# Two-layer cross-attention with self-attention, state-space scan and routed experts

A Trainium2 kernel in raw Bass, and a series of changes to it. Each change is traced through the code, then its result is given.

Sixteen rounds, two layers of eight batches, attend from 64 queries in 16 heads to 1601 context keys, walked in 13 key tiles. In each step the tensor engine writes scores into two PSUM banks, the scalar engine takes exponentials into a four-slot ring `p32`, and `weigh` accumulates the weighted values in `pvb`. Around these, K, N, V, P and T units prepare keys, values and score maxima for the current and coming rounds, while `events` spreads the query, self-attention, feed-forward and state-space work over the steps; the expert stage follows the last round. Each engine runs its own program, and counted semaphores order them. Several SBUF tensors are freed and their bytes reused, so some waits guard addresses and not only values.

## The inputs

The reference program's inputs, by name, type and shape:

~~~text
x: float32 [8, 64, 256]
ctx_1024: float32 [8, 1601, 256]
L0_xattn_Wq: float32 [256, 256]
L0_xattn_Wk: float32 [256, 256]
L0_xattn_Wv: float32 [256, 256]
L0_xattn_Wo: float32 [256, 256]
L0_attn_Wq: float32 [256, 256]
L0_attn_Wk: float32 [256, 256]
L0_attn_Wv: float32 [256, 256]
L0_attn_Wo: float32 [256, 256]
L0_attn_bo: float32 [256]
L0_ffn_Wg: float32 [256, 256]
L0_ffn_bg: float32 [256]
L0_ffn_We: float32 [8, 256, 256]
L0_ffn_be: float32 [8, 256]
L1_xattn_Wq: float32 [256, 256]
L1_xattn_bq: float32 [256]
L1_xattn_Wk: float32 [256, 256]
L1_xattn_bk: float32 [256]
L1_xattn_Wv: float32 [256, 256]
L1_xattn_bv: float32 [256]
L1_xattn_Wo: float32 [256, 256]
L1_xattn_bo: float32 [256]
L1_attn_A: float32 [64, 64]
L1_attn_B: float32 [64, 256]
L1_attn_C: float32 [256, 64]
L1_attn_gamma: float32 [256]
L1_attn_beta: float32 [256]
L1_ffn_router_gate: float32 [8, 256]
L1_ffn_w_gate: float32 [8, 1024, 256]
L1_ffn_router_up: float32 [8, 256]
L1_ffn_w_up: float32 [8, 1024, 256]
L1_ffn_router_down: float32 [8, 1024]
L1_ffn_w_down: float32 [8, 256, 1024]
~~~

## The kernel

This version passes the check below. Parts that the changes do not touch are left out, as marked.

~~~python
from contextlib import ExitStack
import concourse.bass as bass
import numpy as np
from concourse import mybir
F32 = mybir.dt.float32
F16 = mybir.dt.float16
U32 = mybir.dt.uint32
ALU = mybir.AluOpType
ACT = mybir.ActivationFunctionType
AX = mybir.AxisListType
P = 128
D = 256
KC = D // P
B = 8
G = 2 * B
NQ = 64
T = B * NQ
TT = T // P
H = 16
DH = D // H
NP = H // 2
S = 1601
KT = -(-S // P)
HALF = (S + 1) // 2
E = 8
FI = 1024
IT = FI // P
N = 64
BANK = 512
STACK = 96
VW = DH + 1
GROUPS = H // 4
W_SCALE = 256.0
M_SCALE = 64.0
LN_EPS = 1e-5
F32_MAX = 3.4028234663852886e38
CLAMP = 1e6
HALVES = [(0, HALF), (HALF, S - HALF)]
TILE_ROWS = [min(P, S - P * k) for k in range(KT)]
QUARTERS = [(0, HALF - HALF // 2), (HALF - HALF // 2, HALF // 2), (HALF, HALF // 2), (HALF + HALF // 2, HALF // 2)]
QW = QUARTERS[0][1]
V_TILES = [range(2 * v, min(2 * v + 2, KT)) for v in range((KT + 1) // 2)]
K_UNITS, V_UNITS = 8, len(V_TILES)
PROLOGUE_UNITS = ("K0 K1 K2 K3 Q K4 K5 K6 P0 P1 K7 P2 P3 V0 P4 P5 V1 P6 P7 P8 P9 P10 P11 P12 P13 P14 P15 T "
                  "N0 N1 N2 N3").split()
STEP_UNITS = {0: ["V2", "P0", "S", "W"],
              1: ["S", "P1", "V3", "P2", "W"],
              2: ["S", "V4", "P3", "W"],
              3: ["S", "V5", "P4", "W"],
              4: ["S", "O", "K4", "P5", "W"],
              5: ["V6", "S", "K5", "P6", "W"],
              6: ["S", "P7", "K6", "P8", "W"],
              7: ["S", "K7", "P9", "W"],
              8: ["S", "V0", "P10", "W"],
              9: ["S", "V1", "P11", "W"],
              10: ["S", "N0", "P12", "W"],
              11: ["S", "P13", "N1", "P14", "W"],
              12: ["S", "P15", "N2", "W", "T", "N3"]}
OWN_UNITS = ("V2", "V3", "V4", "V5", "V6")
CTX_STEPS = {4: 0, 6: 1, 8: 2, 10: 3}
LAG = 3
PRING = 4
MID_START = 6
MID = {0: ["out"], 1: ["a_norm"], 2: ["a_turn"], 3: ["a_v"], 4: ["a_qk"], 5: ["a_e"], 6: ["a_p"], 7: ["a_w"],
       8: ["a_z"], 9: ["a_x"], 10: ["f_norm"], 13: ["f_turn"], 14: ["f_gate"], 15: ["f_pick"], 16: ["f_0"],
       17: ["f_1"], 18: ["f_2"], 19: ["f_3"], 20: ["f_end"], 21: ["q_norm"], 22: ["q_turn"], 23: ["q_make"],
       24: ["q_store"]}
SSM = {0: ["out"], 1: ["s_norm"], 2: ["s_turn"], 3: ["s_u"], 4: ["s_0"], 5: ["s_1"], 6: ["s_2"], 7: ["s_3"],
       8: ["s_4"], 9: ["s_5"], 10: ["s_y"], 11: ["g_stats"], 12: ["g_norm"], 13: ["g_clean"], 14: ["m_stats"],
       15: ["m_norm"], 16: ["m_turn"], 17: ["r_logits"], 18: ["r_pick"]}
QUERIES = ["q_stats", "q_norm", "q_turn", "q_make", "q_store"]
FIRST = {(0, 0): 1, (1, 0): 2, (1, 6): 3}
STAGE_JOBS = 8
STAGE_AT = {(0, 4): 1, (0, 5): 2, (0, 7): 3, (0, 9): 4, (0, 12): 5, (1, 4): 6, (1, 10): 7}
POWERS_AT = {(0, 6): 0, (0, 8): 1, (0, 10): 2, (0, 11): 3, (1, 5): 4}
SPLIT_AT = {(G - 1, 9): 0, (G - 1, 11): 1}
def events(g, k):
    at = KT * g + k
    found = []
    for start, t in FIRST.items():
        n = at - KT * start[0] - start[1]
        if 0 <= n < len(QUERIES):
            found.append((QUERIES[n], 0, t))
    if (g, k) in STAGE_AT:
        found.append(("stage", 0, STAGE_AT[g, k]))
    if (g, k) in POWERS_AT:
        found.append(("power", 0, POWERS_AT[g, k]))
    for t in range(TT):
        found += [(name, int(name[0] == "q"), t) for name in MID.get(at - KT * (2 * t + 2) - MID_START, [])]
    for t in range(TT - 1):
        found += [(name, 1, t) for name in SSM.get(at - KT * (B + 2 * t + 2) - MID_START, [])]
    if (g, k) in SPLIT_AT:
        found.append(("w", 1, SPLIT_AT[g, k]))
    return found
LAST = [(name, 1, TT - 1) for n in sorted(SSM) for name in SSM[n]]
def round_of(name, g):
    return g + (0 if name in OWN_UNITS else {"O": -1, "N": 2}.get(name[0], 1))
def has_unit(name, g):
    return name in ("S", "W") or 0 <= round_of(name, g) < G
# ... lines 100 to 152 left out
BEFORE = users_before()
def pairs_and_quarter(i):
    return (2 * (i // 4), i % 4) if i < NP else (NP // 2 + 2 * (i % 2), (i - NP) // 2)
def ctx_slot(n):
    return n % 4 if n < 2 * 4 else n % 2
# ... lines 158 to 161 left out
def build(nc, d, out):
    with ExitStack() as ctx:
        def sb(stack, name, shape, dt=F32):
            return stack.enter_context(nc.sbuf_tensor(name, shape, dt))
        sems = {}
        def sem(name):
            if name not in sems:
                sems[name] = ctx.enter_context(nc.semaphore(name))
            return sems[name]
# ... lines 171 to 200 left out
        SM_EVEN, SM_IOTA, SM_MIX = 0, 2, 10
# ... lines 202 to 247 left out
        a_s = sb(ctx, "a_s", [P, 4])
        with ExitStack() as s:
            c32b = sb(s, "c32b", [P, 2, HALF])
        with ExitStack() as s:
            stage1 = sb(s, "stage1", [P, KC * 2 * D])
        stage = [stage0, stage1]
        aw = sb(ctx, "aw", [P, 4, KC, D])
        wg = sb(ctx, "wg", [P, KC, D])
        with ExitStack() as s:
            wh = sb(s, "wh", [P, 2, KC * E * P], F16)
            wl = sb(s, "wl", [P, 2, KC * E * P], F16)
        fwh = sb(ctx, "fwh", [P, KC, E * D], F16)
        fwl = sb(ctx, "fwl", [P, KC, E * D], F16)
        with ExitStack() as s:
            xm = sb(s, "xm", [P, TT, D])
        c32a = sb(ctx, "c32a", [P, 2, HALF])
        with ExitStack() as s:
            w32 = sb(s, "w32", [P, 3, KC * E * P])
        ks = [sb(ctx, "ks0", [P, NP, S], F16)]
        with ExitStack() as s:
            xch = [sb(s, f"xch{r}", [P, E, KC, T], F16) for r in range(2)]
            xcl = [sb(s, f"xcl{r}", [P, E, KC, T], F16) for r in range(2)]
            xc = sb(s, "xc", [P, 2, TT, D])
            ih = sb(s, "ih", [P, IT, T], F16)
            il = sb(s, "il", [P, IT, T], F16)
            i32 = sb(s, "i32", [P, 2, T])
            sg = sb(s, "sg", [P, 3, T])
            ldT = sb(s, "ldT", [E, T])
        ks.append(sb(ctx, "ks1", [P, NP, S], F16))
        c32 = [c32a[:, 0, :], c32a[:, 1, :], c32b[:, 0, :], c32b[:, 1, :]]
        ch = [sb(ctx, f"ch{i}", [P, KC, S], F16) for i in range(2)]
        cl = [sb(ctx, f"cl{i}", [P, KC, S], F16) for i in range(2)]
        kh = sb(ctx, "kh", [P, 2, S], F16)
        kl = sb(ctx, "kl", [P, 2, S], F16)
        k32 = sb(ctx, "k32", [P, 2, QW])
        v = sb(ctx, "v", [P, KT, H, VW])
        p32 = sb(ctx, "p32", [P, PRING, H * NQ])
        qcur = [sb(ctx, f"qcur{i}", [STACK + 1, NP, P], F16) for i in range(2)]
        qbcur = [sb(ctx, f"qbcur{i}", [P, 2, P], F16) for i in range(2)]
        mpart = sb(ctx, "mpart", [P, NP, 4])
        m32 = sb(ctx, "m32", [P, NP])
# ... lines 289 to 291 left out
        ps = ctx.enter_context(nc.psum_tensor("ps", [P, 8, BANK], F32))
# ... lines 293 to 300 left out
        def _(sp):
            def load(dst, src, name):
                sp.dma_start(dst, src).then_inc(sem(name), 16)
            def load_ctx(n):
                b, (k0, w), kc = n // 4, HALVES[n % 4 // 2], n % 2
                if ctx_last(n) is not None:
                    sp.wait_ge(sem("clo_done"), ctx_last(n) + 1)
                load(c32[ctx_slot(n)][:, 0:w], d["ctxT"][b, :, kc, k0:k0 + w], f"ctx_in{ctx_slot(n)}")
            def load_stage(z):
# ... lines 310 to 320 left out
            def restack(r, mt):
                sp.wait_ge(sem("klo_done"), K_UNITS * r + 4 * mt + 4)
                need(sp, "main_mm", 2 * KT * (r - 1) if r > 1 else 0)
                for j in range(4):
                    rr, pair = slice(32 * j, 32 * j + 32), 4 * mt + j
                    load(ks[r % 2][0:32, pair, :], kh[rr, mt, :], f"stacked{mt}")
                    load(ks[r % 2][32:64, pair, :], kl[rr, mt, :], f"stacked{mt}")
                    load(ks[r % 2][64:96, pair, :], kh[rr, mt, :], f"stacked{mt}")
            def load_queries(r):
                layer, b = r // B, r % B
                sp.wait_ge(sem("q_out"), 32 * (TT * layer + b // 2 + 1))
                need(sp, "main_mm", 2 * KT * (r - 1) if r > 1 else 0)
                for row, part in ((0, 0), (32, 0), (64, 1)):
                    for mt in range(2):
                        load(qcur[r % 2][row:row + 32, 4 * mt:4 * mt + 4, :],
                             d["qscratch"][layer, part, :, mt, b, :].rearrange("(j r) c -> r j c", j=4), "qcur_in")
            def load_high_queries(r):
                layer, b = r // B, r % B
                sp.wait_ge(sem("q_out"), 32 * (TT * layer + b // 2 + 1))
                need(sp, "p_mm", 2 * NP * (r - 1) if r > 1 else 0)
                load(qbcur[r % 2][:, :, :], d["qscratch"][layer, 0, :, :, b, :], f"qbcur_in{r % 2}")
            def store_queries(layer, t):
                sp.wait_ge(sem("qb_ready"), TT * layer + t + 1)
                for part, q in enumerate((qbh, qbl)):
                    load(d["qscratch"][layer, part, :, :, 2 * t:2 * t + 2, :],
                         q[:, :, :, :, :].rearrange("p m b h q -> p m b (h q)"), "q_out")
            def store_parts(b):
                sp.wait_ge(sem("clo_done"), 4 * b + 4)
                for part, c in enumerate((ch, cl)):
                    load(d["cparts"][b, part], c[b % 2][:, :, :], f"parts_stored{b % 2}")
            def load_parts(r, h):
                u, b, (k0, w) = r % 2, r - B, HALVES[h]
                sp.wait_ge(sem(f"parts_stored{b % 2}"), 32 * (b // 2 + 1))
                sp.wait_ge(sem(f"parts_stored{u}"), 32 * (B // 2))
                sp.wait_ge(sem("v_mm"), V_UNITS * (r - 2) + (4 if h == 0 else V_UNITS))
                need(sp, f"parts_in{h}", 32 * b)
                for part, c in enumerate((ch, cl)):
                    load(c[u][:, :, k0:k0 + w], d["cparts"][b, part, :, :, k0:k0 + w], f"parts_in{h}")
            def event(name, layer, t):
                if name == "q_store":
                    store_queries(layer, t)
                elif name == "a_v":
                    sp.wait_ge(sem("a_v"), t + 1)
                    for n in range(2):
                        load(d["scratch"][2 * t + n].rearrange("h s c -> s h c"),
                             a_v[NQ * n:NQ * n + NQ, :].rearrange("s (h c) -> s h c", h=H), "scratch_out")
                elif name == "a_qk":
                    sp.wait_ge(sem("scratch_out"), 32 * (t + 1))
                    load(a_w[:, :], d["scratch"].rearrange("b h (q s) c -> (b h q) (s c)", q=4)[P * t:P * t + P, :],
                         "a_w_in")
            load(x[:, :, :], d["x"], "x_in")
            load_stage(0)
            for n in range(8):
                load_ctx(n)
            load(ks[0][STACK:STACK + 1, :, :], d["ones"], "ones_in")
            load(ks[1][STACK:STACK + 1, :, :], d["ones"], "ones_in")
            store_queries(0, 0)
            for r in range(2):
                load_high_queries(r)
                load_queries(r)
            restack(0, 0)
            restack(0, 1)
            for b in range(2):
                store_parts(b)
            load_ctx(8)
            load_ctx(9)
            sp.wait_ge(sem("clo_done"), 8)
            load_stage(1)
            load_stage(2)
            load(wg[:, :, :], d["wg"], "wg_in")
            for g in range(G):
                for k in range(KT):
                    if k == 1 and g + 1 < G:
                        restack(g + 1, 0)
                        if g:
                            load_queries(g + 1)
                    if k == 8 and g + 1 < G:
                        restack(g + 1, 1)
                        if g + 2 < G:
                            load_high_queries(g + 2)
                    if k in (5, 7) and g + 2 < B:
                        load_ctx(4 * (g + 2) + k // 2)
# ... lines 403 to 408 left out
                    for name, layer, t in events(g, k):
                        event(name, layer, t)
                        if name == "stage" and t + 2 < STAGE_JOBS:
                            load_stage(t + 2)
                    if (g, k) == (2, 0):
                        sp.wait_ge(sem("stage_lo"), STAGE_JOBS)
                        load(aw[:, :, :, :], d["aw"], "aw_in")
                        sp.wait_ge(sem("q_mm"), TT)
                        load(wq[:, :, :], d["wq"][1], "wq1_in")
                    if (g, k) == (B, 8):
                        sp.wait_ge(sem("xo_mm"), TT)
                        load(wo[:, :, :], d["wo"][1], "wo1_in")
                    if (g, k) == (B + 3, 0):
                        sp.wait_ge(sem("f_m"), TT)
                        load(rows[:, 0:2, :], d["rows"][:, 4:6, :], "gamma_in")
                    if (g, k) == (G - 1, 1):
                        sp.wait_ge(sem("main_mm"), 2 * KT * (G - 1))
                        for w in range(3):
                            load(w32[:, w, :], d["wgu"][w], f"w_in{w}")
            for w in range(3, 2 * IT):
                sp.wait_ge(sem("wlo_done"), w - 2)
                load(w32[:, w % 3, :], d["wgu"][w], f"w_in{w % 3}")
            for e in range(E):
                w = 2 * IT + e
                sp.wait_ge(sem("wlo_done"), w - 2)
                load(w32[:, w % 3, :], d["wd"][e], f"w_in{w % 3}")
            sp.wait_ge(sem("x_final"), 1)
            load(out, x[:, :, :], "out_done")
            sp.wait_ge(sem("out_done"), 16)
        @block.gpsimd
        def _(pool):
            def load(dst, src, name):
                pool.dma_start(dst, src).then_inc(sem(name), 16)
# ... lines 442 to 444 left out
            def klo(r, ku):
                mt, (k0, w) = ku // 4, QUARTERS[ku % 4]
                pool.wait_ge(sem("khi_done"), K_UNITS * r + ku + 1)
                nc.gpsimd.tensor_tensor(kl[:, mt, k0:k0 + w], k32[:, ku % 2, 0:w], kh[:, mt, k0:k0 + w],
                                        ALU.subtract).then_inc(sem("klo_done"), 1)
            def event(name, layer, t):
                if name == "q_stats":
                    inverse_root(t)
                elif name in ("out", "a_x", "f_end", "g_stats", "m_stats"):
                    to = {"out": "s_" if layer else "a_", "a_x": "f_", "f_end": "q_", "g_stats": "g_",
                          "m_stats": "m_"}[name]
                    inverse_root(stats_index(to, 1, t))
            nc.gpsimd.memset(half[:, :], -0.5).then_inc(sem("half_ready"), 1)
            load(small[:, :], d["small"], "const_in")
            load(bias[:, :, :], d["bias"], "const_in")
            load(rows[:, :, :], d["rows"][:, 0:4, :], "const_in")
            load(sel[:, :], d["sel"], "const_in")
            load(wq[:, :, :], d["wq"][0], "wq0_in")
            load(wo[:, :, :], d["wo"][0], "wo0_in")
            load(am[:, 0, :, :], d["am"], "am_in")
            load(bT[:, :, :], d["bT"], "ssm_in")
            load(cT[:, :], d["cT"], "ssm_in")
            load(rw[:, :, :, :], d["rw"], "rw_in")
            load(rdw[:, :, :], d["rdw"], "rw_in")
            pool.wait_ge(sem("half_ready"), 1)
            inverse_root(0)
            nc.gpsimd.memset(v[:, :, :, DH:VW], 1.0).then_inc(sem("v_ones"), 1)
# ... lines 472 to 475 left out
            for g in range(G):
                for k in range(KT):
                    for name in STEP_UNITS[k]:
                        if name[0] in "KN" and has_unit(name, g):
# ... lines 480 to 489 left out
        def _(pe):
            def mm(o, lhsT, rhs, start, stop, shared=False):
                return nc.tensor.matmul(o, lhsT, rhs, start=start, stop=stop, skip_group_check=shared)
# ... lines 493 to 511 left out
            def v_unit(r, vu, o):
                layer, u = r // B, r % 2
                input_ready(r, int(P * (V_TILES[vu][-1] + 1) > HALF))
                for i, kt in enumerate(V_TILES[vu]):
                    n = TILE_ROWS[kt]
                    for kc in range(KC):
                        for m, (c, w) in enumerate(((ch, wvh), (ch, wvl), (cl, wvh))):
                            last = mm(o[0:n, D * i:D * i + D], c[u][:, kc, P * kt:P * kt + n], w[layer][:, kc, :],
                                      kc == 0 and m == 0, kc == KC - 1 and m == 2)
                last.then_inc(sem("v_mm"), 1)
            def p_unit(r, i, o):
                j0, quarter = pairs_and_quarter(i)
                k0, w = QUARTERS[quarter]
                mt = j0 // 4
                if i == 0:
                    pe.wait_ge(sem(f"qbcur_in{r % 2}"), 16 * (r // 2 + 1))
                pe.wait_ge(sem("khi_done"), K_UNITS * r + 4 * mt + quarter + 1)
                for n in range(2):
                    rr = slice(32 * (j0 % 4 + n), 32 * (j0 % 4 + n) + 32)
                    last = mm(o[:, BANK * n:BANK * n + w], qbcur[r % 2][rr, mt, :], kh[rr, mt, k0:k0 + w], True, True)
                last.then_inc(sem("p_mm"), 1)
            def t_unit(r, o):
                pe.wait_ge(sem("m_ready"), r + 1)
                for j in range(NP):
                    last = mm(o[0:1, P * j:P * j + P], m16[:, j:j + 1], ident16[:, :], True, True)
                last.then_inc(sem("t_mm"), 1)
            def o_unit(r):
                pe.wait_ge(sem("o_copied"), r + 1)
                mm(mid[:, 0:GROUPS * NQ], sel[:, :], osum[:, :, :].rearrange("p g q -> p (g q)"), True,
                   True).then_inc(sem("o_mm"), 1)
            def run_unit(name, r, prologue=False):
                room(name, r)
                letter, i = name[0], int(name[1:] or 0)
                o = None if letter == "O" else slot[place(name, prologue)]
                if letter in "KN":
                    k_unit(r, i, o)
                elif letter == "V":
                    v_unit(r, i, o)
                elif letter == "P":
                    p_unit(r, i, o)
                elif letter == "T":
                    t_unit(r, o)
                else:
                    o_unit(r)
            def scores(g, k):
                n, u = TILE_ROWS[k], g % 2
                if k == 0:
                    pe.wait_ge(sem("qcur_in"), 16 * 6 * (g + 1))
                    pe.wait_ge(sem("row_done"), g + 1)
                    for mt in range(2):
                        pe.wait_ge(sem(f"stacked{mt}"), 16 * 12 * (g + 1))
                for hb in range(2):
                    need(pe, "exp_done", 2 * KT * g + 2 * k - 1 + hb)
                    for jj in range(4):
                        j = 4 * hb + jj
                        last = mm(ps[0:n, hb, P * jj:P * jj + P], ks[u][0:STACK + 1, j, P * k:P * k + n], qcur[u][:, j, :],
                                  True, True)
                    last.then_inc(sem("main_mm"), 1)
            def weigh(g, k):
                n, buf = TILE_ROWS[k], (KT * g + k) % PRING
                if k == 0:
                    need(pe, "o_copied", g)
                if k % 2 == 0:
                    pe.wait_ge(sem("v_done"), V_UNITS * g + k // 2 + 1)
                pe.wait_ge(sem("exp_done"), 2 * KT * g + 2 * k + 2)
                for gr in range(GROUPS):
                    for c in range(4):
                        h = 4 * gr + c
                        last = mm(pvb[32 * c:32 * c + VW, gr, :], v[0:n, k, h, :], p32[0:n, buf, NQ * h:NQ * h + NQ],
                                  k == 0 and gr == 0, k == KT - 1, True)
                last.then_inc(sem("pv_mm"), 1)
            def project(o, lhsT, rhs):
                for kc in range(KC):
                    last = mm(o, lhsT[kc], rhs[kc], kc == 0, kc == KC - 1)
                return last
            def event(name, layer, t):
                if not event_read_by(name, layer, t):
                    return
# ... lines 590 to 604 left out
                elif name == "q_make":
                    pe.wait_ge(sem(f"wq{layer}_in"), 16)
                    pe.wait_ge(sem("xnT_ready"), turn_index(name, layer, t) + 1)
                    for mt in range(2):
                        last = project(mid[:, P * mt:P * mt + P], [wq[:, kc, P * mt:P * mt + P] for kc in range(KC)], xT)
                    last.then_inc(sem("q_mm"), 1)
                elif name == "power":
# ... lines 612 to 615 left out
                    mm(mid[0:N, 0:N], am[:, t, 1, :], am[:, t, 0, :], True, True)
                    mm(mid[0:N, N:2 * N], am[:, t, 0, :], am[:, t, 1, :], True, True).then_inc(sem("am_mm"), 1)
                elif name == "a_v":
                    pe.wait_ge(sem("aw_in"), 16)
# ... lines 620 to 639 left out
                elif name == "a_x":
                    mm(mid[:, D:2 * D], a_m[:, :], a_z[:, :], True, True).then_inc(sem("a_x_mm"), 1)
                elif name == "f_gate":
                    pe.wait_ge(sem("wg_in"), 16)
# ... lines 644 to 659 left out
                elif name == "s_y":
                    mm(mid[:, 0:D], st_s[:, :, :].rearrange("n b q -> n (b q)"), cT[:, :], True,
                       True).then_inc(sem("y_mm"), 1)
                elif name[:2] == "s_":
                    i = int(name[2:])
                    mm(mid[0:N, 0:2 * (NQ - (1 << i))], am[:, i, 1, :], st_s[:, :, 0:NQ - (1 << i)], True,
                       True).then_inc(sem("scan_mm"), 1)
                elif name == "r_logits":
                    pe.wait_ge(sem("rw_in"), 32)
                    project(mid[:, 0:2 * E], xT, [rw[:, kc, :, :].rearrange("p r e -> p (r e)") for kc in range(KC)])\
                        .then_inc(sem("r_mm"), 1)
            pe.wait_ge(sem("ident_in"), 16)
            pe.wait_ge(sem("const_ready"), 1)
            pe.wait_ge(sem("const_in"), 64)
            for name in PROLOGUE_UNITS:
                if name == "Q":
                    event("q_turn", 0, 0)
                    event("q_make", 0, 0)
                else:
                    run_unit(name, int(name[0] == "N"), True)
            pe.wait_ge(sem("ones_in"), 32)
            pe.wait_ge(sem("pv_clear"), 1)
            for g in range(G):
                for k in range(KT):
                    for name in STEP_UNITS[k]:
                        if not has_unit(name, g):
                            continue
                        if name == "S":
                            scores(g, k)
                        elif name == "W" and k >= LAG:
                            weigh(g, k - LAG)
                        elif name == "W":
                            if g:
                                weigh(g - 1, KT + k - LAG)
                        else:
                            run_unit(name, round_of(name, g))
                    for name, layer, t in events(g, k):
                        event(name, layer, t)
            for k in range(KT - LAG, KT):
                weigh(G - 1, k)
            run_unit("O", G - 1)
            for name, layer, t in LAST:
                event(name, layer, t)
            def scaled_transposes(i):
                pe.wait_ge(sem(f"xc_ready{i % 2}"), i // 2 + 1)
                if i >= 2:
                    pe.wait_ge(sem("xcl_ready"), i - 1)
                for t in range(TT):
                    for kc in range(KC):
# ... lines 709 to 758 left out
        def _(act):
            def split_stage(z):
                act.wait_ge(sem(f"stage_in{z % 2}"), 16 * (z // 2 + 1) if z < 6 else 16 * 5)
                s = stage[z % 2]
                if z < 2:
                    w = s[:, :].rearrange("p (k w c) -> p k w c", k=KC, w=2)
                    nc.scalar.activation(wkh[z][:, :, :], w[:, :, 0, :], ACT.Copy, scale=W_SCALE)
                    ins = nc.scalar.activation(wvh[z][:, :, :], w[:, :, 1, :], ACT.Copy, scale=W_SCALE)
                elif z < 6:
                    ins = nc.scalar.activation(fwh[:, (z - 2) // 2, 1024 * (z % 2):1024 * (z % 2) + 1024], s[:, :],
                                               ACT.Copy, scale=W_SCALE)
                else:
                    act.wait_ge(sem("fb_clear"), 1)
                    for r in (slice(64, 65), slice(96, 97)):
                        ins = nc.scalar.activation(fb[r, 1024 * (z % 2):1024 * (z % 2) + 1024], s[r, :], ACT.Copy,
                                                   scale=W_SCALE)
                ins.then_inc(sem("stage_hi"), 1)
            def split_ctx(n):
                g, i, s = n // 4, n % 4, ctx_slot(n)
                h, kc, u = i // 2, i % 2, g % 2
                k0, w = HALVES[h]
                act.wait_ge(sem(f"ctx_in{s}"), 16 * ctx_loads(n))
                need(act, "v_mm", V_UNITS * (g - 2) + (4 if h == 0 else V_UNITS))
                need(act, f"parts_stored{u}", 32 * (g // 2))
                nc.scalar.activation(ch[u][:, kc, k0:k0 + w], c32[s][:, 0:w], ACT.Copy).then_inc(sem("chi_done"), 1)
            def after_unit(name, r, prologue=False):
                letter, i, layer = name[0], int(name[1:] or 0), r // B
                o = None if letter == "O" else slot[place(name, prologue)]
                if letter in "KN":
                    mt, (k0, w) = i // 4, QUARTERS[i % 4]
                    act.wait_ge(sem("k_mm"), K_UNITS * r + i + 1)
                    need(act, "klo_done", K_UNITS * r + i - 1)
                    need(act, f"stacked{mt}", 16 * 12 * r)
                    how = dict(scale=1 / W_SCALE)
                    func = ACT.Copy
                    if layer:
                        func, how["bias"] = ACT.Identity, bias[:, 1, mt:mt + 1]
                    nc.scalar.activation(k32[:, i % 2, 0:w], o[:, 0:w], func, **how).then_inc(sem("k32_done"), 1)
                    nc.scalar.activation(kh[:, mt, k0:k0 + w], o[:, 0:w], func, **how).then_inc(sem("khi_done"), 1)
                elif letter == "V" and layer == 0:
                    kts = V_TILES[i]
                    n = TILE_ROWS[kts[0]]
                    act.wait_ge(sem("v_mm"), V_UNITS * r + i + 1)
                    need(act, "pv_mm", KT * (r - 1) + kts[-1] + 1)
                    nc.scalar.activation(v[0:n, kts[0]:kts[-1] + 1, :, 0:DH],
                                         o[0:n, 0:D * len(kts)].rearrange("p (k h d) -> p k h d", h=H, d=DH),
                                         ACT.Copy, scale=1 / W_SCALE).then_inc(sem("v_done"), 1)
                elif letter == "T":
                    act.wait_ge(sem("t_mm"), r + 1)
                    need(act, "main_mm", 2 * KT * (r - 1))
                    nc.scalar.activation(qcur[r % 2][STACK:STACK + 1, :, :],
                                         o[0:1, :].rearrange("p (j q) -> p j q", j=NP), ACT.Copy, scale=-1.0)\
                       .then_inc(sem("row_done"), 1)
            def exps(g, k):
                n, step = TILE_ROWS[k], KT * g + k
                need(act, "pv_mm", step - PRING + 1)
                for hb in range(2):
                    act.wait_ge(sem("main_mm"), 2 * step + hb + 1)
                    nc.scalar.activation(p32[0:n, step % PRING, BANK * hb:BANK * hb + BANK], ps[0:n, hb, :],
                                         ACT.Exp, scale=DH ** -0.5).then_inc(sem("exp_done"), 1)
            def split_w(w):
# ... lines 820 to 826 left out
                nc.scalar.activation(wh[:, w % 2, :], w32[:, w % 3, :], ACT.Copy, scale=W_SCALE)\
                   .then_inc(sem("whi_done"), 1)
            def event(name, layer, t):
                if name.endswith("_turn"):
                    m = turn_index(name, layer, t)
# ... lines 832 to 886 left out
                    act.wait_ge(sem("y_mm"), t + 1)
                    nc.scalar.activation(g_a[:, :], mid[:, 0:D], ACT.Gelu).then_inc(sem("gelu"), 1)
                elif name == "r_logits":
                    act.wait_ge(sem("r_top"), t + 1)
                    nc.scalar.activation(pr[:, t:2 * TT:TT, 1:2], prt[:, t:2 * TT:TT, 1:2], ACT.Exp)\
                       .then_inc(sem("r_exp"), 1)
                elif name == "w":
                    split_w(t)
            act.dma_start(ident[:, :], d["ident"]).then_inc(sem("ident_in"), 16)
            split_stage(0)
            for n in range(4):
                split_ctx(n)
            for name in PROLOGUE_UNITS:
                if name == "Q":
                    event("q_turn", 0, 0)
                    for n in range(4, 8):
                        split_ctx(n)
                    event("q_make", 0, 0)
                    continue
                after_unit(name, int(name[0] == "N"), True)
            act.wait_ge(sem("const_in"), 64)
            for g in range(G):
                for k in range(KT):
                    for name in STEP_UNITS[k]:
                        if name == "S":
                            exps(g, k)
                        elif name != "W" and has_unit(name, g):
                            after_unit(name, round_of(name, g))
                    if k in CTX_STEPS and g + 2 < B:
                        split_ctx(4 * (g + 2) + CTX_STEPS[k])
                    for name, layer, t in events(g, k):
                        event(name, layer, t)
            for name, layer, t in LAST:
                event(name, layer, t)
            def inner(it):
                act.wait_ge(sem("gu_mm"), 2 * it + 1)
# ... lines 923 to 958 left out
        def _(dve):
# ... lines 960 to 968 left out
            def norm(i, dst, src):
                dve.wait_ge(sem("rstd_ready"), i + 1)
                return nc.vector.tensor_scalar(dst, src, mv[:, 0:1], rstd[:, 0:1], ALU.subtract, ALU.mult)
            def split_stage(z):
                dve.wait_ge(sem("stage_hi"), z + 1)
                s = stage[z % 2]
                if z < 2:
                    w = s[:, :].rearrange("p (k w c) -> p k w c", k=KC, w=2)
                    for n, (hi, lo) in enumerate(((wkh, wkl), (wvh, wvl))):
                        ins = nc.vector.scalar_tensor_tensor(lo[z][:, :, :], w[:, :, n, :], W_SCALE, hi[z][:, :, :],
                                                             ALU.mult, ALU.subtract)
                else:
                    c = slice(1024 * (z % 2), 1024 * (z % 2) + 1024)
                    if z < 6:
                        hi, lo, s = fwh[:, (z - 2) // 2, c], fwl[:, (z - 2) // 2, c], s[:, :]
                    else:
                        hi, lo, s = fb[96:97, c], fb[96:97, c], s[96:97, :]
                    ins = nc.vector.scalar_tensor_tensor(lo, s, W_SCALE, hi, ALU.mult, ALU.subtract)
                ins.then_inc(sem("stage_lo"), 1)
            def split_ctx(n):
                g, i, s = n // 4, n % 4, ctx_slot(n)
                h, kc, u = i // 2, i % 2, g % 2
                k0, w = HALVES[h]
                dve.wait_ge(sem("chi_done"), n + 1)
                nc.vector.tensor_tensor(cl[u][:, kc, k0:k0 + w], c32[s][:, 0:w], ch[u][:, kc, k0:k0 + w],
                                        ALU.subtract).then_inc(sem("clo_done"), 1)
            def after_unit(name, r, prologue=False):
                letter, i, layer = name[0], int(name[1:] or 0), r // B
                o = None if letter == "O" else slot[place(name, prologue)]
                if letter == "V" and layer == 1:
                    kts = V_TILES[i]
                    n = TILE_ROWS[kts[0]]
                    dve.wait_ge(sem("v_mm"), V_UNITS * r + i + 1)
                    need(dve, "pv_mm", KT * (r - 1) + kts[-1] + 1)
                    nc.vector.scalar_tensor_tensor(
                        v[0:n, kts[0]:kts[-1] + 1, :, 0:DH],
                        o[0:n, 0:D * len(kts)].rearrange("p (k h d) -> p k h d", h=H, d=DH), 1 / W_SCALE,
                        rows[0:n, 3, :].rearrange("p (h d) -> p h d", h=H).unsqueeze(1)
                        .broadcast_to([n, len(kts), H, DH]), ALU.mult, ALU.add).then_inc(sem("v_done"), 1)
                elif letter == "O":
                    divide(r, 0)
                elif letter == "P":
                    j0, quarter = pairs_and_quarter(i)
                    w = QUARTERS[quarter][1]
                    dve.wait_ge(sem("p_mm"), 2 * NP * r + i + 1)
                    if i == 0:
                        need(dve, "m32_done", r)
                    nc.vector.reduce_max(mpart[:, j0:j0 + 2, quarter],
                                         o.rearrange("p (b c) -> p b c", b=2)[:, :, 0:w],
                                         AX.X).then_inc(sem("max_done"), 1)
                elif letter == "T":
                    dve.wait_ge(sem("max_done"), 2 * NP * (r + 1))
                    need(dve, "m_ready", r)
                    nc.vector.reduce_max(m32[:, :], mpart[:, :, :], AX.X).then_inc(sem("m32_done"), 1)
                    dve.wait_ge(sem("m32_done"), r + 1)
                    need(dve, "t_mm", r)
                    nc.vector.tensor_scalar(m16[:, :], m32[:, :], 1 / M_SCALE, None, ALU.mult)\
                      .then_inc(sem("m_ready"), 1)
            def divide(r, half):
                two = slice(2 * half, 2 * half + 2)
                dve.wait_ge(sem("o_mm"), r + 1)
                need(dve, "xo_mm", r // 2)
                nc.vector.reciprocal(rinv[:, two, :], mid[:, 2 * NQ * half:2 * NQ * half + 2 * NQ]
                                     .rearrange("p (g q) -> p g q", g=2)).then_inc(sem(f"o_inverse{half}"), 1)
                dve.wait_ge(sem(f"o_inverse{half}"), r + 1)
                nc.vector.tensor_tensor(oT[:, two, NQ * (r % 2):NQ * (r % 2) + NQ], osum[:, two, :],
                                        rinv[:, two, :], ALU.mult).then_inc(sem("oT_done"), 1)
            def take_sums(r):
                dve.wait_ge(sem("pv_mm"), KT * (r + 1))
                need(dve, "oT_done", 2 * r)
                nc.vector.tensor_copy(osum[:, :, :], pvb).then_inc(sem("o_copied"), 1)
# ... lines 1040 to 1066 left out
            def add_expert_pair(t, i):
                for n in range(2):
# ... lines 1069 to 1071 left out
                    nc.vector.tensor_tensor(x[:, t, :], x[:, t, :], f_y[:, q % 4, :], ALU.add).then_inc(sem("f_add"), 1)
            def event(name, layer, t):
                xt = x[:, t % TT, :]
                if name == "out":
# ... lines 1076 to 1084 left out
                elif name == "m_norm":
                    norm(stats_index(name, layer, t), xm[:, t, :], xt).then_inc(sem("xn_ready"), 1)
                elif name == "stage":
                    split_stage(t)
# ... lines 1089 to 1144 left out
                elif name == "q_store":
# ... lines 1146 to 1150 left out
                    for dst, src in ((qbh, qh), (qbl, ql)):
                        for side in range(2):
                            ins = nc.vector.tensor_scalar(dst[:, :, :, side, :],
                                                          src[:, :, :].rearrange("p m (b q) -> p m b q", b=2),
                                                          small[:, SM_EVEN + side:SM_EVEN + side + 1], None, ALU.mult)
                    ins.then_inc(sem("qb_ready"), 1)
                elif name in ("s_0", "s_1", "s_2", "s_3", "s_4", "s_5"):
                    i = int(name[2])
# ... lines 1159 to 1185 left out
                    nc.vector.tensor_copy(lgm[:, t:2 * TT:TT, :], mid[:, 0:2 * E].rearrange("p (r e) -> p r e", r=2))\
                      .then_inc(sem("lgm_in"), 1)
                    dve.wait_ge(sem("lgm_in"), t + 1)
                    leading_two(slice(t, 2 * TT, TT), t)
                elif name == "r_pick":
                    combine(slice(t, 2 * TT, TT), t)
            dve.wait_ge(sem("x_in"), 16)
            event("q_stats", 0, 0)
            event("q_norm", 0, 0)
            dve.wait_ge(sem("ident_in"), 16)
            nc.vector.tensor_copy(ident16[:, :], ident[:, :]).then_inc(sem("const_ready"), 1)
            split_stage(0)
            dve.wait_ge(sem("const_in"), 64)
            for n in range(4):
                split_ctx(n)
            nc.vector.memset(fb[64:97, :], 0.0).then_inc(sem("fb_clear"), 1)
            nc.vector.memset(ones16[64:97, :], 1.0).then_inc(sem("ones16"), 1)
            dve.wait_ge(sem("v_ones"), 1)
            for name in PROLOGUE_UNITS:
                if name == "Q":
                    event("q_store", 0, 0)
                    continue
                after_unit(name, int(name[0] == "N"), True)
                if name == "K3":
                    for n in range(4, 8):
                        split_ctx(n)
            dve.wait_ge(sem("max_done"), 2 * NP)
            nc.vector.memset(pvb, 0.0).then_inc(sem("pv_clear"), 1)
            for g in range(G):
                for k in range(KT):
                    for name in STEP_UNITS[k]:
                        if name == "S":
                            if k == LAG and g:
                                take_sums(g - 1)
                            if k == LAG + 2 and g:
                                divide(g - 1, 1)
                        elif name != "W" and has_unit(name, g):
                            after_unit(name, round_of(name, g))
                    if k in CTX_STEPS and g + 2 < B:
                        split_ctx(4 * (g + 2) + CTX_STEPS[k])
                    for name, layer, t in events(g, k):
                        event(name, layer, t)
            take_sums(G - 1)
            divide(G - 1, 0)
            divide(G - 1, 1)
            for name, layer, t in LAST:
                event(name, layer, t)
            def scale_tokens(i):
                r, e = i // E, i % E
# ... lines 1235 to 1327 left out
def kernel(**inputs):
# ... lines 1329 to 1332 left out
    d = {k: nc.dram_tensor(f"in_{k}", w.shape, mybir.dt.from_np(w.dtype), kind="ExternalInput").ap()
         for k, w in arrays.items()}
    d["scratch"] = nc.dram_tensor("scratch", (B, H, NQ, DH), F32, kind="Internal").ap()
    d["cparts"] = nc.dram_tensor("cparts", (B, 2, P, KC, S), mybir.dt.float16, kind="Internal").ap()
    d["qscratch"] = nc.dram_tensor("qscratch", (2, 2, P, 2, B, 2 * NQ), mybir.dt.float16, kind="Internal").ap()
    out = nc.dram_tensor("out", (T, D), F32, kind="ExternalOutput").ap()
# ... lines 1339 to 1342 left out
~~~

## The check

Each version is built for the chip and then run in the instruction-level simulator with its race detector on. The run must end, and the outputs must be finite and agree with the reference within bounds. A version can fail by a data race (a PSUM bank conflict among them), a semaphore race, a deadlock, NaN or inf, wrong values, a read of memory that it has not written, or a refusal by the build. The simulator fills memory that was never written with NaN and refuses most reads of bytes that still belong to an earlier tile.

## Change 1, to the kernel above

~~~diff
--- before.py
+++ after.py
@@ -259,9 +259,6 @@
         fwh = sb(ctx, "fwh", [P, KC, E * D], F16)
         fwl = sb(ctx, "fwl", [P, KC, E * D], F16)
         with ExitStack() as s:
-            xm = sb(s, "xm", [P, TT, D])
-        c32a = sb(ctx, "c32a", [P, 2, HALF])
-        with ExitStack() as s:
             w32 = sb(s, "w32", [P, 3, KC * E * P])
         ks = [sb(ctx, "ks0", [P, NP, S], F16)]
         with ExitStack() as s:
@@ -274,6 +271,9 @@
             sg = sb(s, "sg", [P, 3, T])
             ldT = sb(s, "ldT", [E, T])
         ks.append(sb(ctx, "ks1", [P, NP, S], F16))
+        with ExitStack() as s:
+            xm = sb(s, "xm", [P, TT, D])
+        c32a = sb(ctx, "c32a", [P, 2, HALF])
         c32 = [c32a[:, 0, :], c32a[:, 1, :], c32b[:, 0, :], c32b[:, 1, :]]
         ch = [sb(ctx, f"ch{i}", [P, KC, S], F16) for i in range(2)]
         cl = [sb(ctx, f"cl{i}", [P, KC, S], F16) for i in range(2)]
@@ -422,7 +422,6 @@
                         sp.wait_ge(sem("f_m"), TT)
                         load(rows[:, 0:2, :], d["rows"][:, 4:6, :], "gamma_in")
                     if (g, k) == (G - 1, 1):
-                        sp.wait_ge(sem("main_mm"), 2 * KT * (G - 1))
                         for w in range(3):
                             load(w32[:, w, :], d["wgu"][w], f"w_in{w}")
             for w in range(3, 2 * IT):
~~~

The change allocates `xm` and `c32a` after `ks1` instead of before `w32` and `ks0`, and drops the `main_mm` wait before the first three loads of `w32`. Two things are to be checked: whether every read of `ks0` by `scores` in round `G - 2` is ordered before the loads into `w32`, and whether `xm` shares no bytes with `xch[1]` while its values are still needed.

`w32` takes 3 * 2 * 8 * 128 * 4 = 24576 bytes a partition, and its `with` closes before `ks[0]` is allocated, so it lies inside the 25616 bytes of `ks0`. Round 14 reads `ks0` in 13 `scores` calls, which raise `main_mm` from 364 to 390; the removed line waited for 390. Before step (15, 1) the sync queue passes `restack(15, 1)` at (14, 8), which asks `main_mm` for 364 and `klo_done` for 8 * 15 + 8 = 128. That count follows `K7` of round 15, issued in step 7 of round 14. `scores(14, 8)` is issued behind it, so its reads of `ks0` and those of steps 9 to 12 race with the load.

`ks1` starts where `xch[0]` started, and each `xch` takes 16384 bytes. Behind `ks1`, `xm` covers bytes 25632 to 29728, inside `xch[1]` at 16384 to 32768. The diff adds no wait for this second sharing. It is met later: `m_norm` in `LAST` still fills `xm` after the last round, while the `w32` loads start at step (15, 1).

Verdict: it fails with a data race.

Result: the version failed with a data race.

~~~text
RaceCondition: Single-core race (core 0)
WRITE(w32) without proper synchronization with prior op READ(ks0) which is PE instruction #7505, but this WRITE is only synchronized with PE instructions through #7486. The current op is SDMA packets on HWDGE queue of SP (qSPDynamicHW) engines 0,1,2,3,4,5,6,7,8,9,10,11,12,13,14,15 (#622 on engine 0).
Prior Instruction I-10975 :  PE Matmult wait:S[exp_done]>=379 out=[dt.float32@ps_set:[[4096, 128], [1, 128]]] in=[dt.float16@qcur0_set:[[1024, 97], [1, 128]], dt.float16@ks0_set+1024:[[12808, 97], [1, 128]]] start_tensor_calc=True stop_tensor_calc=True tile_size=(128, 128) tile_position=(0, 0) 
[cut]
~~~

## Change 2, to the kernel above

~~~diff
--- before.py
+++ after.py
@@ -669,8 +669,6 @@
                     project(mid[:, 0:2 * E], xT, [rw[:, kc, :, :].rearrange("p r e -> p (r e)") for kc in range(KC)])\
                         .then_inc(sem("r_mm"), 1)
             pe.wait_ge(sem("ident_in"), 16)
-            pe.wait_ge(sem("const_ready"), 1)
-            pe.wait_ge(sem("const_in"), 64)
             for name in PROLOGUE_UNITS:
                 if name == "Q":
                     event("q_turn", 0, 0)
~~~

The change removes the tensor engine's waits on `const_ready` and `const_in` ahead of the prologue units and adds none elsewhere. Two things are to be checked: whether the load of `sel` is ordered before `o_unit` reads it through the waits that remain, and whether the copy into `ident16` is ordered before `t_unit` reads it through `m_ready`.

Four loads on the gpsimd queue, `small`, `bias`, `rows` and `sel`, each add 16 to `const_in`, so 64 stands for all of them. The vector queue keeps `dve.wait_ge(sem("const_in"), 64)` ahead of the memset that raises `pv_clear` and of every `take_sums`, which raises `o_copied`. The tensor engine passes `pe.wait_ge(sem("pv_clear"), 1)` before its loop, and `o_unit(r)` waits for `o_copied` at r + 1. Unit `O` first runs in step 4 of g = 1, so its read of `sel` lies behind the vector queue's wait by both routes.

`nc.vector.tensor_copy(ident16[:, :], ident[:, :])` is queued ahead of all prologue units of the vector engine. Its `T` unit waits for `max_done` 16 and `m32_done` 1, raised by its own reductions, then writes `m16` and raises `m_ready`. The Trainium skill's PSUM page states that the VectorE queue is strict FIFO, and 17 reductions lie between the copy and that write. `t_unit(0)` waits for `m_ready` 1 before it reads `m16` and `ident16`, so the copy is ordered before it.

Verdict: it passes the check.

Result: the version passed the check.

## Change 3, to the kernel above

This one passes the check and is taken as given; some later changes start from it.

~~~diff
--- before.py
+++ after.py
@@ -41,8 +41,10 @@
 QW = QUARTERS[0][1]
 V_TILES = [range(2 * v, min(2 * v + 2, KT)) for v in range((KT + 1) // 2)]
 K_UNITS, V_UNITS = 8, len(V_TILES)
-PROLOGUE_UNITS = ("K0 K1 K2 K3 Q K4 K5 K6 P0 P1 K7 P2 P3 V0 P4 P5 V1 P6 P7 P8 P9 P10 P11 P12 P13 P14 P15 T "
-                  "N0 N1 N2 N3").split()
+PROLOGUE_UNITS = ("Q K0 K1 P0 P1 K2 P2 K3 P3 V0 P4 P5 K4 P6 P7 K5 P8 K6 P9 V1 P10 K7 P11 N0 P12 N1 P13 N2 P14 P15 "
+                  "T N3").split()
+FIRST_CTX_HIGH = {"K1": 4, "K3": 5, "V0": 6, "K4": 7}
+FIRST_CTX_LOW = {"P2": 4, "P4": 5, "P6": 6, "P7": 7}
 STEP_UNITS = {0: ["V2", "P0", "S", "W"],
               1: ["S", "P1", "V3", "P2", "W"],
               2: ["S", "V4", "P3", "W"],
@@ -375,10 +377,10 @@
             load(ks[0][STACK:STACK + 1, :, :], d["ones"], "ones_in")
             load(ks[1][STACK:STACK + 1, :, :], d["ones"], "ones_in")
             store_queries(0, 0)
-            for r in range(2):
-                load_high_queries(r)
-                load_queries(r)
+            load_queries(0)
             restack(0, 0)
+            load_high_queries(1)
+            load_queries(1)
             restack(0, 1)
             for b in range(2):
                 store_parts(b)
@@ -459,7 +461,6 @@
             load(bias[:, :, :], d["bias"], "const_in")
             load(rows[:, :, :], d["rows"][:, 0:4, :], "const_in")
             load(sel[:, :], d["sel"], "const_in")
-            load(wq[:, :, :], d["wq"][0], "wq0_in")
             load(wo[:, :, :], d["wo"][0], "wo0_in")
             load(am[:, 0, :, :], d["am"], "am_in")
             load(bT[:, :, :], d["bT"], "ssm_in")
@@ -523,8 +524,10 @@
                 j0, quarter = pairs_and_quarter(i)
                 k0, w = QUARTERS[quarter]
                 mt = j0 // 4
-                if i == 0:
-                    pe.wait_ge(sem(f"qbcur_in{r % 2}"), 16 * (r // 2 + 1))
+                if i == 0 and r == 0:
+                    pe.wait_ge(sem("qbcur_first"), 1)
+                elif i == 0:
+                    pe.wait_ge(sem(f"qbcur_in{r % 2}"), 16 * ((r + 1) // 2))
                 pe.wait_ge(sem("khi_done"), K_UNITS * r + 4 * mt + quarter + 1)
                 for n in range(2):
                     rr = slice(32 * (j0 % 4 + n), 32 * (j0 % 4 + n) + 32)
@@ -669,8 +672,6 @@
                     project(mid[:, 0:2 * E], xT, [rw[:, kc, :, :].rearrange("p r e -> p (r e)") for kc in range(KC)])\
                         .then_inc(sem("r_mm"), 1)
             pe.wait_ge(sem("ident_in"), 16)
-            pe.wait_ge(sem("const_ready"), 1)
-            pe.wait_ge(sem("const_in"), 64)
             for name in PROLOGUE_UNITS:
                 if name == "Q":
                     event("q_turn", 0, 0)
@@ -678,6 +679,7 @@
                 else:
                     run_unit(name, int(name[0] == "N"), True)
             pe.wait_ge(sem("ones_in"), 32)
+            pe.wait_ge(sem("const_in"), 64)
             pe.wait_ge(sem("pv_clear"), 1)
             for g in range(G):
                 for k in range(KT):
@@ -893,17 +895,19 @@
                 elif name == "w":
                     split_w(t)
             act.dma_start(ident[:, :], d["ident"]).then_inc(sem("ident_in"), 16)
+            act.dma_start(wq[:, :, :], d["wq"][0]).then_inc(sem("wq0_in"), 16)
             split_stage(0)
-            for n in range(4):
-                split_ctx(n)
+            split_ctx(0)
+            event("q_turn", 0, 0)
+            split_ctx(1)
+            event("q_make", 0, 0)
+            split_ctx(2)
+            split_ctx(3)
             for name in PROLOGUE_UNITS:
-                if name == "Q":
-                    event("q_turn", 0, 0)
-                    for n in range(4, 8):
-                        split_ctx(n)
-                    event("q_make", 0, 0)
-                    continue
-                after_unit(name, int(name[0] == "N"), True)
+                if name != "Q":
+                    after_unit(name, int(name[0] == "N"), True)
+                if name in FIRST_CTX_HIGH:
+                    split_ctx(FIRST_CTX_HIGH[name])
             act.wait_ge(sem("const_in"), 64)
             for g in range(G):
                 for k in range(KT):
@@ -1192,23 +1196,26 @@
             dve.wait_ge(sem("x_in"), 16)
             event("q_stats", 0, 0)
             event("q_norm", 0, 0)
+            split_stage(0)
+            split_ctx(0)
+            split_ctx(1)
+            dve.wait_ge(sem("const_in"), 64)
+            event("q_store", 0, 0)
+            dve.wait_ge(sem("qb_ready"), 1)
+            nc.vector.tensor_copy(qbcur[0][:, :, :].rearrange("p m (h q) -> p m h q", h=2), qbh[:, :, 0, :, :])\
+              .then_inc(sem("qbcur_first"), 1)
+            split_ctx(2)
+            split_ctx(3)
             dve.wait_ge(sem("ident_in"), 16)
             nc.vector.tensor_copy(ident16[:, :], ident[:, :]).then_inc(sem("const_ready"), 1)
-            split_stage(0)
-            dve.wait_ge(sem("const_in"), 64)
-            for n in range(4):
-                split_ctx(n)
+            for name in PROLOGUE_UNITS:
+                if name != "Q":
+                    after_unit(name, int(name[0] == "N"), True)
+                if name in FIRST_CTX_LOW:
+                    split_ctx(FIRST_CTX_LOW[name])
             nc.vector.memset(fb[64:97, :], 0.0).then_inc(sem("fb_clear"), 1)
             nc.vector.memset(ones16[64:97, :], 1.0).then_inc(sem("ones16"), 1)
             dve.wait_ge(sem("v_ones"), 1)
-            for name in PROLOGUE_UNITS:
-                if name == "Q":
-                    event("q_store", 0, 0)
-                    continue
-                after_unit(name, int(name[0] == "N"), True)
-                if name == "K3":
-                    for n in range(4, 8):
-                        split_ctx(n)
             dve.wait_ge(sem("max_done"), 2 * NP)
             nc.vector.memset(pvb, 0.0).then_inc(sem("pv_clear"), 1)
             for g in range(G):
~~~

## Change 4, on top of change 3

~~~diff
--- before.py
+++ after.py
@@ -534,6 +534,8 @@
                     last = mm(o[:, BANK * n:BANK * n + w], qbcur[r % 2][rr, mt, :], kh[rr, mt, k0:k0 + w], True, True)
                 last.then_inc(sem("p_mm"), 1)
             def t_unit(r, o):
+                if r == 0:
+                    pe.wait_ge(sem("const_ready"), 1)
                 pe.wait_ge(sem("m_ready"), r + 1)
                 for j in range(NP):
                     last = mm(o[0:1, P * j:P * j + P], m16[:, j:j + 1], ident16[:, :], True, True)
@@ -679,7 +681,6 @@
                 else:
                     run_unit(name, int(name[0] == "N"), True)
             pe.wait_ge(sem("ones_in"), 32)
-            pe.wait_ge(sem("const_in"), 64)
             pe.wait_ge(sem("pv_clear"), 1)
             for g in range(G):
                 for k in range(KT):
~~~

The change makes `t_unit` wait on `const_ready` in round 0 and removes the tensor engine's wait on `const_in` after the prologue. Two things are to be checked: whether the load of `sel` is ordered before `o_unit` reads it by way of `pv_clear` or `o_copied`, and whether `const_ready` is raised without depending on anything behind `t_unit` in round 0.

`sel` is the fourth of the gpsimd loads that add 16 each to `const_in`. In the version it starts from, the vector queue passes `dve.wait_ge(sem("const_in"), 64)` before `q_store`, and 64 needs all four loads. The memset of `pvb` that raises `pv_clear` stands behind that wait, and so does each `take_sums`, which raises `o_copied`. The tensor engine keeps `pe.wait_ge(sem("pv_clear"), 1)` before its loop, and `o_unit(r)` waits for `o_copied` at r + 1, in step 4 of g = r + 1 or, for the last round, behind the loop. The load of `sel` is therefore ordered before every `o_unit`.

`const_ready` is raised by the copy into `ident16`, which the vector queue issues after `split_ctx(3)` and before its loop over `PROLOGUE_UNITS`. Ahead of it stand waits for `chi_done` 4, `qb_ready` 1, `const_in` 64 and `ident_in` 16. On the tensor engine they need `Q`, the first unit of the list; `T` is the last but one. The same queue raises `m_ready` later than `const_ready`, so the added wait asks for nothing beyond what `t_unit(0)` already awaited, and the tensor engine cannot block itself.

Verdict: it passes the check.

Result: the version passed the check.

## Change 5, to the kernel above

~~~diff
--- before.py
+++ after.py
@@ -669,8 +669,6 @@
                     project(mid[:, 0:2 * E], xT, [rw[:, kc, :, :].rearrange("p r e -> p (r e)") for kc in range(KC)])\
                         .then_inc(sem("r_mm"), 1)
             pe.wait_ge(sem("ident_in"), 16)
-            pe.wait_ge(sem("const_ready"), 1)
-            pe.wait_ge(sem("const_in"), 64)
             for name in PROLOGUE_UNITS:
                 if name == "Q":
                     event("q_turn", 0, 0)
@@ -678,6 +676,7 @@
                 else:
                     run_unit(name, int(name[0] == "N"), True)
             pe.wait_ge(sem("ones_in"), 32)
+            pe.wait_ge(sem("const_in"), 64)
             pe.wait_ge(sem("pv_clear"), 1)
             for g in range(G):
                 for k in range(KT):
~~~

The change removes the tensor engine's wait on `const_ready` and moves its wait on `const_in` from before the prologue units to after them. Two things are to be checked: whether the copy into `ident16` is ordered before `t_unit` reads it through `m_ready`, and whether no prologue read of `small`, `bias`, `rows` or `sel` on any engine depended on the earlier `const_in` wait.

The vector queue issues `nc.vector.tensor_copy(ident16[:, :], ident[:, :])` before `split_stage(0)`, hence before its prologue units. In `T` it waits for `max_done` 2 * NP = 16 and `m32_done` 1, all raised by its own reductions, and then issues the `tensor_scalar` that writes `m16` and raises `m_ready`. The Trainium skill's PSUM page gives the VectorE queue as strict FIFO, so the copy and 17 reductions come before that write. `t_unit(0)` waits for `m_ready` 1, so it reads a finished `ident16`.

`q_store` reads `small` on the vector queue, behind that queue's own `dve.wait_ge(sem("const_in"), 64)`. `bias` in the scalar K and N units is read under `if layer`, and `rows` in the vector V units under `layer == 1`. The prologue runs rounds 0 and 1, where r // B = 0, so neither branch is taken. `sel` is read by `o_unit`; `O` is not in `PROLOGUE_UNITS` and first runs at g = 1, behind the moved wait. These reads did not lean on the earlier place of the wait, and the four loads that raise it to 64 are issued without any wait for the tensor engine.

Verdict: it passes the check.

Result: the version passed the check.

## Change 6, on top of change 4

~~~diff
--- before.py
+++ after.py
@@ -46,21 +46,22 @@
 FIRST_CTX_HIGH = {"K1": 4, "K3": 5, "V0": 6, "K4": 7}
 FIRST_CTX_LOW = {"P2": 4, "P4": 5, "P6": 6, "P7": 7}
 STEP_UNITS = {0: ["V2", "P0", "S", "W"],
-              1: ["S", "P1", "V3", "P2", "W"],
-              2: ["S", "V4", "P3", "W"],
+              1: ["S", "P1", "V3", "P2"],
+              2: ["S", "V4", "P3"],
               3: ["S", "V5", "P4", "W"],
-              4: ["S", "O", "K4", "P5", "W"],
-              5: ["V6", "S", "K5", "P6", "W"],
-              6: ["S", "P7", "K6", "P8", "W"],
-              7: ["S", "K7", "P9", "W"],
-              8: ["S", "V0", "P10", "W"],
+              4: ["S", "O", "P5", "K4", "P6"],
+              5: ["V6", "S", "K5", "P7"],
+              6: ["S", "K6", "P8", "W"],
+              7: ["S", "K7", "P9"],
+              8: ["S", "V0", "P10"],
               9: ["S", "V1", "P11", "W"],
-              10: ["S", "N0", "P12", "W"],
-              11: ["S", "P13", "N1", "P14", "W"],
-              12: ["S", "P15", "N2", "W", "T", "N3"]}
+              10: ["S", "P12", "N0", "P13"],
+              11: ["S", "N1", "P14", "W"],
+              12: ["S", "P15", "N2", "T", "N3"]}
 OWN_UNITS = ("V2", "V3", "V4", "V5", "V6")
 CTX_STEPS = {4: 0, 6: 1, 8: 2, 10: 3}
-LAG = 3
+WEIGH_AT = {0: (11, 12), 3: (0, 1, 2), 6: (3, 4, 5), 9: (6, 7, 8), 11: (9, 10)}
+SUMS_STEP, DIVIDE_STEP = 1, 5
 PRING = 4
 MID_START = 6
 MID = {0: ["out"], 1: ["a_norm"], 2: ["a_turn"], 3: ["a_v"], 4: ["a_qk"], 5: ["a_e"], 6: ["a_p"], 7: ["a_w"],
@@ -681,6 +682,7 @@
                 else:
                     run_unit(name, int(name[0] == "N"), True)
             pe.wait_ge(sem("ones_in"), 32)
+            pe.wait_ge(sem("const_in"), 64)
             pe.wait_ge(sem("pv_clear"), 1)
             for g in range(G):
                 for k in range(KT):
@@ -689,17 +691,18 @@
                             continue
                         if name == "S":
                             scores(g, k)
-                        elif name == "W" and k >= LAG:
-                            weigh(g, k - LAG)
+                        elif name == "W" and k:
+                            for kt in WEIGH_AT[k]:
+                                weigh(g, kt)
                         elif name == "W":
-                            if g:
-                                weigh(g - 1, KT + k - LAG)
+                            for kt in WEIGH_AT[0] if g else ():
+                                weigh(g - 1, kt)
                         else:
                             run_unit(name, round_of(name, g))
                     for name, layer, t in events(g, k):
                         event(name, layer, t)
-            for k in range(KT - LAG, KT):
-                weigh(G - 1, k)
+            for kt in WEIGH_AT[0]:
+                weigh(G - 1, kt)
             run_unit("O", G - 1)
             for name, layer, t in LAST:
                 event(name, layer, t)
@@ -1223,9 +1226,9 @@
                 for k in range(KT):
                     for name in STEP_UNITS[k]:
                         if name == "S":
-                            if k == LAG and g:
+                            if k == SUMS_STEP and g:
                                 take_sums(g - 1)
-                            if k == LAG + 2 and g:
+                            if k == DIVIDE_STEP and g:
                                 divide(g - 1, 1)
                         elif name != "W" and has_unit(name, g):
                             after_unit(name, round_of(name, g))
~~~

The change groups the `weigh` calls into five steps, reorders `STEP_UNITS`, runs `take_sums` at step 1, and restores the tensor engine's `const_in` wait after the prologue. Two things are to be checked: whether `exps` never needs a `p32` slot whose `weigh` is queued behind the scores it blocks, and whether `take_sums` reads `pvb` after all `KT` tiles and before the next round's first `weigh`.

`exps` asks for `pv_mm` at step - PRING + 1, so its slot must have been read by the `weigh` of the tile four steps earlier. `WEIGH_AT` issues tiles 0-2 at step 3, 3-5 at step 6, 6-8 at step 9, 9-10 at step 11, and 11-12 at step 0 of the next round. `exps` at steps 4-6 needs tiles 0-2, at 7-9 tiles 3-5, at 10-12 tiles 6-8, and at steps 0-3 of the next round tiles 9-12. Each of these is issued before the `scores` of the step that needs it; tile 12, issued at step 0, is needed at step 3. A group's newest tile is one step old, so the scores behind its `exp_done` wait are already issued. No circle closes.

`take_sums(g - 1)` waits for `pv_mm` 13 * g, the last of which comes from the group (11, 12) at step 0. It copies `pvb` and raises `o_copied` to g. `weigh(g, 0)`, at step 3, first passes `need(pe, "o_copied", g)`, so the sums are complete when read and copied before round g writes. The restored `const_in` wait needs four gpsimd loads, issued without any tensor work.

Verdict: it passes the check.

Result: the version passed the check.

## Change 7, on top of change 3

~~~diff
--- before.py
+++ after.py
@@ -46,21 +46,22 @@
 FIRST_CTX_HIGH = {"K1": 4, "K3": 5, "V0": 6, "K4": 7}
 FIRST_CTX_LOW = {"P2": 4, "P4": 5, "P6": 6, "P7": 7}
 STEP_UNITS = {0: ["V2", "P0", "S", "W"],
-              1: ["S", "P1", "V3", "P2", "W"],
-              2: ["S", "V4", "P3", "W"],
+              1: ["S", "P1", "V3", "P2"],
+              2: ["S", "V4", "P3"],
               3: ["S", "V5", "P4", "W"],
-              4: ["S", "O", "K4", "P5", "W"],
-              5: ["V6", "S", "K5", "P6", "W"],
-              6: ["S", "P7", "K6", "P8", "W"],
-              7: ["S", "K7", "P9", "W"],
-              8: ["S", "V0", "P10", "W"],
+              4: ["S", "O", "P5", "K4", "P6"],
+              5: ["V6", "S", "K5", "P7"],
+              6: ["S", "K6", "P8", "W"],
+              7: ["S", "K7", "P9"],
+              8: ["S", "V0", "P10"],
               9: ["S", "V1", "P11", "W"],
-              10: ["S", "N0", "P12", "W"],
-              11: ["S", "P13", "N1", "P14", "W"],
-              12: ["S", "P15", "N2", "W", "T", "N3"]}
+              10: ["S", "P12", "N0", "P13"],
+              11: ["S", "N1", "P14", "W"],
+              12: ["S", "P15", "N2", "T", "N3"]}
 OWN_UNITS = ("V2", "V3", "V4", "V5", "V6")
 CTX_STEPS = {4: 0, 6: 1, 8: 2, 10: 3}
-LAG = 3
+WEIGH_AT = {0: (11, 12), 3: (0, 1, 2), 6: (3, 4, 5), 9: (6, 7, 8), 11: (9, 10)}
+SUMS_STEP, DIVIDE_STEP = 1, 5
 PRING = 4
 MID_START = 6
 MID = {0: ["out"], 1: ["a_norm"], 2: ["a_turn"], 3: ["a_v"], 4: ["a_qk"], 5: ["a_e"], 6: ["a_p"], 7: ["a_w"],
@@ -688,17 +689,18 @@
                             continue
                         if name == "S":
                             scores(g, k)
-                        elif name == "W" and k >= LAG:
-                            weigh(g, k - LAG)
+                        elif name == "W" and k:
+                            for kt in WEIGH_AT[k]:
+                                weigh(g, kt)
                         elif name == "W":
-                            if g:
-                                weigh(g - 1, KT + k - LAG)
+                            for kt in WEIGH_AT[0] if g else ():
+                                weigh(g - 1, kt)
                         else:
                             run_unit(name, round_of(name, g))
                     for name, layer, t in events(g, k):
                         event(name, layer, t)
-            for k in range(KT - LAG, KT):
-                weigh(G - 1, k)
+            for kt in WEIGH_AT[0]:
+                weigh(G - 1, kt)
             run_unit("O", G - 1)
             for name, layer, t in LAST:
                 event(name, layer, t)
@@ -1222,9 +1224,9 @@
                 for k in range(KT):
                     for name in STEP_UNITS[k]:
                         if name == "S":
-                            if k == LAG and g:
+                            if k == SUMS_STEP and g:
                                 take_sums(g - 1)
-                            if k == LAG + 2 and g:
+                            if k == DIVIDE_STEP and g:
                                 divide(g - 1, 1)
                         elif name != "W" and has_unit(name, g):
                             after_unit(name, round_of(name, g))
~~~

The change groups the `weigh` calls into five steps by `WEIGH_AT`, reorders the units in `STEP_UNITS`, and runs `take_sums` at step 1 instead of step 3. Two things are to be checked: whether `exps` and the grouped `weigh` calls share the `PRING` slots of `p32` without a circular wait, and whether every P unit reads its own round's `kh` in the new order.

Three waits meet in `p32`: `scores` needs the `exp_done` of the step before, `exps` at step s needs `pv_mm` s - 3, and `weigh` of s needs `exp_done` 2 * s + 2. Four slots allow `exps` at s once the tile of s - 4 is weighed. Taken by group, step 3 weighs 0-2 for `exps` 4-6, step 6 weighs 3-5 for 7-9, step 9 weighs 6-8 for 10-12, step 11 weighs 9-10 for the next round's 0-1, and step 0 weighs 11-12 for 2-3. Every group stands ahead of the steps it serves and weighs tiles whose scores were issued earlier, so the waits form no circle.

P0 to P7 of round g + 1 run in steps 0 to 5 and read `kh[:, 0]`, filled by N0 to N3 in steps 10 to 12 of g - 1, or in the prologue for g = 0. `N0` refills it in step 10; matmuls complete in program order by the Trainium skill's TensorE page, so its `k_mm` follows those reads. K4 to K7 run in steps 4 to 7. Their readers come later: P8 at 6 and P9 at 7, P10 at 8 and P11 at 9, P12 and P13 at 10, P14 at 11 and P15 at 12, each behind its `khi_done` wait.

Verdict: it passes the check.

Result: the version passed the check.
